# A change to a kernel

A Trainium2 kernel in raw Bass. Each change is traced through the code before it is run; then its result is given, and at the end why.

## The inputs

From the reference program:

~~~python
kernel_name = 'mk_decoder_preln_d2_seqx_r8_f06bf8'
~~~

The reference program's inputs, by name, type and shape:

~~~text
x: float32 [4, 256, 128]
ctx_1024: float32 [4, 256, 128]
fside_BxSx4_0: float32 [4, 256, 4]
L0_attn_A: float32 [128, 128]
L0_attn_Bm: float32 [128, 128]
L0_attn_W_imp: float32 [128, 128]
L0_attn_W_ctx: float32 [128, 128]
L0_xattn_Wq: float32 [128, 128]
L0_xattn_bq: float32 [128]
L0_xattn_Wk: float32 [128, 128]
L0_xattn_bk: float32 [128]
L0_xattn_Wv: float32 [128, 128]
L0_xattn_bv: float32 [128]
L0_xattn_Wo: float32 [128, 128]
L0_xattn_bo: float32 [128]
L0_ffn_gate_w: float32 [128, 8]
L0_ffn_w1: float32 [8, 128, 512]
L0_ffn_w2: float32 [8, 512, 128]
L1_attn_w_q: float32 [128, 128]
L1_attn_w_k: float32 [128, 128]
L1_attn_w_v: float32 [128, 128]
L1_attn_w_o: float32 [128, 128]
L1_xattn_Wq: float32 [1024, 128]
L1_xattn_bq: float32 [1024]
L1_xattn_Wk: float32 [1024, 128]
L1_xattn_bk: float32 [1024]
L1_xattn_Wv: float32 [1024, 128]
L1_xattn_bv: float32 [1024]
L1_xattn_Wo: float32 [128, 1024]
L1_xattn_bo: float32 [128]
L1_xattn_Wg: float32 [16, 8]
L1_xattn_bg: float32 [16]
L1_ffn_weight: float32 [128, 128]
L1_ffn_aux_weight1: float32 [128, 128]
L1_ffn_aux_weight2: float32 [128, 128]
L1_ffn_bias: float32 [128]
~~~

## The kernel

This version passes the check below. Parts that the changes do not touch are left out, as marked.

~~~python
from contextlib import ExitStack
import concourse.bass as bass
import numpy as np
from concourse import mybir
F32 = mybir.dt.float32
BF16 = mybir.dt.bfloat16
I32 = mybir.dt.int32
ALU = mybir.AluOpType
ACT = mybir.ActivationFunctionType
AX_X = mybir.AxisListType.X
B, S, D = 4, 256, 128
T = B * S
P = 128
NT = T // P
KB = S // P
H = 16
# ... lines 17 to 20 left out
E, F = 8, 512
FC = F // P
DK = 64
# ... lines 24 to 32 left out
def columns(parts):
    at, out = 0, {}
# ... lines 35 to 42 left out
class Parts:
    pass
class Link:
    def __init__(self, eng, sem, before=0):
        self.eng, self.sem, self.n = eng, sem, before
    def __call__(self, ins):
        self.n += 1
        ins.then_inc(self.sem, 1)
        self.eng.wait_ge(self.sem, self.n)
def half(t4):
    return slice(t4 * 512, t4 * 512 + 512)
def tile(t):
    return slice(t * P, t * P + P)
# ... lines 56 to 62 left out
def norm_vector(dve, k, s):
    step = Link(dve, s.norm_step, s.nth * NORM_STEPS)
    for t in range(NT):
        ins = dve.bn_stats(k.stats[:, t, :], k.x[:, t, :])
    step(ins)
    for t in range(NT):
        ins = dve.bn_aggr(k.mv[:, t, :], k.stats[:, t, :])
# ... lines 70 to 73 left out
    for _ in range(3):
        step(dve.tensor_tensor(k.newton[:, :], k.rstd[:, :], k.rstd[:, :], ALU.mult))
        step(dve.scalar_tensor_tensor(out=k.newton[:, :], in0=k.newton[:, :], scalar=-0.5, in1=k.var[:, :],
                                      op0=ALU.mult, op1=ALU.mult))
        step(dve.scalar_tensor_tensor(out=k.rstd[:, :], in0=k.newton[:, :], scalar=1.5, in1=k.rstd[:, :],
                                      op0=ALU.add, op1=ALU.mult))
    for t in range(NT):
        dve.tensor_scalar(k.z[:, t, :], k.x[:, t, :], k.mv[:, t, 0:1], k.rstd[:, t:t + 1],
                          ALU.subtract, ALU.mult).then_inc(s.z_ready, 1)
# ... lines 83 to 94 left out
def load_phase(nc, k, ins):
    with nc.Block() as block:
        @block.sync
        def _(sp):
            sp.dma_start(k.x[:, :, :], ins["x"].rearrange("(t p) d -> p t d", p=P)).then_inc(k.x_loaded, 16)
# ... lines 100 to 105 stand in the diff
            act.wait_ge(k.const_loaded, 16)
# ... lines 107 to 114 stand in the diff
    power_act = k.sem("scan_power_T_copied")
    level_done = [k.sem(f"scan_level_done_{i}") for i in range(2)]
    copied = [k.sem(f"scan_copied_{i}") for i in range(2)]
    out_ready = k.sem("scan_out_ready")
    W = k.w
# ... lines 120 to 153 stand in the diff
            norm_tensor(pe, k, s)
            pe.wait_ge(k.weights_loaded, 16)
            def square(level):
                if level > 1:
                    pe.wait_ge(power_dve, level - 1)
                    pe.wait_ge(power_act, level - 1)
                pe.matmul(k.ps[:, 6, 0:P], power(level - 1, 1), power(level - 1, 0), start=True, stop=True)
                pe.matmul(k.ps[:, 7, 0:P], power(level - 1, 0), power(level - 1, 1), start=True,
                          stop=True).then_inc(power_step, 1)
            for level in range(1, LEVELS):
                square(level)
# ... lines 165 to 168 left out
            pe.wait_ge(power_dve, LEVELS - 1)
            for level in range(LEVELS):
                shift = 1 << level
                for i in range(2):
                    pe.wait_ge(copied[i], level + 1)
                    for b in range(2):
                        at = b * S
# ... lines 176 to 179 left out
            for i in range(2):
                pe.wait_ge(copied[i], LEVELS + 1)
# ... lines 182 to 188 left out
class Ring:
# ... lines 190 to 192 left out
        self.at = {item: n for n, item in enumerate(self.steps)}
# ... lines 194 to 201 left out
    def wait_read(self, eng, item, of=None):
# ... lines 203 to 206 left out
    def wait_ready(self, eng, item):
        eng.wait_ge(self.ready, self.at[item] + 1)
# ... lines 209 to 256 left out
def narrow_buffers(nc, k, ctx, sublayer):
    def sb(name, shape, dt=F32):
        return ctx.enter_context(nc.sbuf_tensor(f"{sublayer}_{name}", shape, dt))
# ... lines 260 to 282 left out
    step = Link(pool, s.prep)
# ... lines 284 to 302 left out
    for at in HIGH_AT[which]:
        src = heads_of(n.full[which], i).unsqueeze(2).broadcast_to([P, 4 * H, at[1], HD])
        ins = act.activation(segments(n, which, i, at), src, ACT.Copy)
# ... lines 306 to 308 left out
    for at in MIDDLE_AT[which]:
        src = heads_of(n.full[which], i).unsqueeze(2).broadcast_to([P, 4 * H, at[1], HD])
        ins = act.activation(segments(n, which, i, at), src, ACT.Copy)
# ... lines 312 to 321 left out
def narrow_tensor(pe, k, n, s, kinds):
    for item in s.plan:
# ... lines 324 to 345 left out
        elif kind == "X":
            j, kb = item[2:4]
            s.turned.wait_read(pe, ("M", b))
            for i in range(2):
                h = G * j + 2 * item[4] + i
                at = k.ps[:, bank, i * S:i * S + S]
# ... lines 352 to 355 left out
        elif kind == "P":
# ... lines 357 to 361 left out
            at = kb * S if kinds == 2 else 0
# ... lines 363 to 376 left out
def narrow_scalar(act, k, n, s, scale):
    for item in s.plan:
# ... lines 379 to 385 left out
        elif kind == "X":
# ... lines 387 to 391 left out
            act.activation(n.e[:, r % 4, 2 * item[4]:2 * item[4] + 2, :].rearrange("p g c -> p (g c)"),
                           k.ps[:, s.scoresT.place(item), :], ACT.Exp, scale=scale).then_inc(s.scoresT.freed["act"], 1)
            if kind == "X" and item[2:] == (0, 0, 0) and n.gaps:
                act.wait_ge(s.gap_ready, b + 1)
                gap = n.mw[:, KB * b:KB * b + KB, :, :]
                act.activation(gap, gap, ACT.Exp, scale=scale).then_inc(s.gap_exp, 1)
def narrow_vector(dve, k, n, s, kinds):
    top = Link(dve, s.top_step)
    step = Link(dve, s.mix_step)
    def split_top(b):
# ... lines 402 to 408 left out
        dve.tensor_tensor(part(2), rest, part(1), ALU.subtract).then_inc(s.top_ready, 1)
# ... lines 410 to 414 left out
    def mix(b, i, bank):
        t = KB * b + i
        if kinds == 1:
# ... lines 418 to 420 left out
            ins = dve.tensor_tensor(n.att[:, t, :].rearrange("p (a h c) -> p a h c", h=G, c=HD), o[:, :, :, 0:HD],
# ... lines 422 to 437 left out
        for kd in range(2):
            ins = dve.tensor_tensor(n.tmp[:, kd, :, :, :], o[:, :, kd, :, 0:HD],
                                    grouped(n.mt[:, kd, :]).unsqueeze(3).broadcast_to([P, NG, G, HD]), ALU.mult)
        step(ins)
        dve.tensor_tensor(n.att[:, t, :].rearrange("p (a h c) -> p a h c", h=G, c=HD), n.tmp[:, 0, :, :, :],
                          n.tmp[:, 1, :, :, :], ALU.add).then_inc(s.turned.freed["dve"], 1)
# ... lines 444 to 495 left out
def copy_values(dve, k, n, s, bank, before, bias):
    for i in range(2):
# ... lines 498 to 502 left out
        else:
            ins = dve.tensor_tensor(dst, src, k.rows[:, ROW_AT[bias]].rearrange("p (h c) -> p h c", c=HD)
                                    .unsqueeze(1).broadcast_to([P, 4, H, HD]), ALU.add)
# ... lines 506 to 511 left out
def cross_phase(nc, k):
    s = narrow_sems(k, "cross")
    W = k.w
    with ExitStack() as ctx:
        n = narrow_buffers(nc, k, ctx, "cross")
        n.gaps = True
        block = ctx.enter_context(nc.Block())
        @block.gpsimd
        def _(pool):
# ... lines 521 to 527 stand in the diff
                    "p (t d) -> p t d", d=D), row_over_tiles(k, "b" + which + "0", 4), ALU.add)\
                   .then_inc(s.full_ready[which], 1)
            for i in range(2):
                full("k", 2, 0, i)
            norm_vector(dve, k, s)
# ... lines 533 to 539 left out
            dve.tensor_tensor(k.x[:, :, :], k.x[:, :, :], row_over_tiles(k, "bo0", NT), ALU.add).then_inc(s.bias_added, 1)
# ... lines 541 to 545 left out
        @block.scalar
        def _(act):
            act.wait_ge(s.prep, PREPARED)
            split_scalar_high(act, n, s, "k", 0)
            split_scalar_high(act, n, s, "k", 1)
            norm_scalar(act, k, s)
            split_scalar_middle(act, n, s, "k", 0)
            split_scalar(act, n, s, "q", 0)
            split_scalar_middle(act, n, s, "k", 1)
            split_scalar(act, n, s, "q", 1)
            narrow_scalar(act, k, n, s, HD ** -0.5)
            project_scalar(act, k, s)
        @block.tensor
        def _(pe):
            pe.wait_ge(k.ctx_loaded, 16)
            project_in(pe, k, s, 2, k.ctxT, W["wk0"])
            project_in(pe, k, s, 4, k.ctxT, W["wv0"])
            norm_tensor(pe, k, s)
            wait_zT(pe, s)
            project_in(pe, k, s, 6, k.zT, W["wq0"])
            pe.wait_ge(s.full_ready["q"], 2)
            pe.wait_ge(s.full_ready["k"], 2)
            pe.wait_ge(s.v_copied, 2)
            narrow_tensor(pe, k, n, s, 2)
            project_tensor(pe, k, s, n.att, W["wo0"])
def moe_phase(nc, k, ins):
# ... lines 572 to 581 left out
    with ExitStack() as ctx:
        def sb(name, shape):
            return ctx.enter_context(nc.sbuf_tensor(name, shape, F32))
# ... lines 585 to 593 left out
        block = ctx.enter_context(nc.Block())
        @block.sync
        def _(sp):
            sp.dma_start(w1[:, :, :], ins["w1"].rearrange("e d f -> d e f")).then_inc(loaded, 16)
            sp.dma_start(w2[:, :, :, :], ins["w2"].rearrange("e (c p) d -> p e c d", p=P)).then_inc(loaded, 16)
        @block.vector
        def _(dve):
# ... lines 601 to 617 left out
            dve.tensor_tensor(c3[:, :], c2[:, :], c1[:, :], ALU.subtract).then_inc(gap_ready, 1)
# ... lines 619 to 624 left out
            for e in range(E):
                for t in range(NT):
# ... lines 627 to 629 left out
                    dve.scalar_tensor_tensor(out=k.x[:, t, :], in0=k.ps[:, 2 * (e % 2) + t // 4, tile(t % 4)],
                                             scalar=comb[:, t, e:e + 1], in1=k.x[:, t, :], op0=ALU.mult,
                                             op1=ALU.add).then_inc(added, 1)
        @block.scalar
        def _(act):
            norm_scalar(act, k, s)
            act.wait_ge(gap_ready, 1)
            act.activation(c4[:, :], c3[:, :], ACT.Exp).then_inc(gap_exp, 1)
            for i in range(E * 2 * FC):
                e, c, part = i // (2 * FC), i // 2 % FC, i % 2
                act.wait_ge(hidden_ready, i + 1)
                if e >= 2:
                    act.wait_ge(expert_ready, (e - 1) * NT)
                act.activation(h[:, e % 2, c, half(part)], k.ps[:, 4 + i % 4, :], ACT.Gelu_apprx_tanh)\
                   .then_inc(gelu_done, 1)
        @block.tensor
        def _(pe):
# ... lines 647 to 674 left out
def rotary_phase(nc, k):
# ... lines 676 to 678 left out
    with ExitStack() as ctx:
        n = narrow_buffers(nc, k, ctx, "rotary")
        n.gaps = False
        block = ctx.enter_context(nc.Block())
        @block.gpsimd
        def _(pool):
            narrow_prepare(pool, n, s)
        @block.vector
        def _(dve):
            step = Link(dve, rope_step)
            def rope(bank, i, which, before):
                dve.wait_ge(s.proj_ready, before + i + 1)
                src = k.ps[:, bank + i, :].rearrange("p (b c) -> p b c", b=2)
                pairs = k.ps[:, bank + i, :].rearrange("p (b c two) -> p b c two", b=2, two=2)
# ... lines 693 to 697 left out
                for even in range(2):
                    ins = dve.tensor_tensor(by_sin.rearrange("p (b c two) -> p b c two", b=2, two=2)[:, :, :, even],
# ... lines 700 to 702 left out
                dve.tensor_tensor(n.full[which][:, 4 * i:4 * i + 4, :].rearrange("p t c -> p (t c)"), by_cos, by_sin,
                                  ALU.add).then_inc(s.full_ready[which], 1)
# ... lines 705 to 718 left out
        @block.scalar
        def _(act):
            norm_scalar(act, k, s)
            act.wait_ge(s.prep, PREPARED)
            for i in range(2):
                split_scalar_high(act, n, s, "q", i)
                split_scalar_high(act, n, s, "k", i)
                split_scalar_middle(act, n, s, "q", i)
                split_scalar_middle(act, n, s, "k", i)
            narrow_scalar(act, k, n, s, HD ** -0.5)
            project_scalar(act, k, s)
        @block.tensor
        def _(pe):
            norm_tensor(pe, k, s)
            wait_zT(pe, s)
            project_in(pe, k, s, 2, k.zT, W["wq1"])
            project_in(pe, k, s, 4, k.zT, W["wk1"])
            project_in(pe, k, s, 6, k.zT, W["wv1"])
            pe.wait_ge(s.full_ready["q"], 2)
            pe.wait_ge(s.full_ready["k"], 2)
# ... lines 739 to 883 stand in the diff
        front = ([("K", b, j) for j in range(2)] + [("Q", b, j) for j in range(2)] + [("V", b, j) for j in range(2)]
                 if b < B else [])
        late = [("G", b - 1, 1, j) for j in range(NQ // 2)] if b else []
        while front or late:
            if front:
# ... lines 889 to 891 left out
        sc = [("S", b, i, j) for i in range(KB) for j in range(4)] if b < B else []
# ... lines 893 to 901 left out
        if b < B:
# ... lines 903 to 909 left out
def box_phase(nc, k, ins):
    s = norm_sems(k, "box")
# ... lines 912 to 934 left out
    with ExitStack() as ctx:
        def sb(name, shape, dt=F32):
            return ctx.enter_context(nc.sbuf_tensor(name, shape, dt))
# ... lines 938 to 946 left out
        pairs = sb("box_pairs", [P, 2, NQ, P])
# ... lines 948 to 952 left out
        block = ctx.enter_context(nc.Block())
        r5 = slice(RPAIR, RPAIR + RSUM)
        rows = RPAIR + RSUM
# ... lines 956 to 958 left out
        def _(sp):
            sp.dma_start(wide[:, :], ins["wide"]).then_inc(k.wide_loaded, 16)
            sp.dma_start(sums[0:RPAIR, :, :].rearrange("p (n q) h -> p n (q h)", q=QG),
                         ins["wg_rows"].unsqueeze(1).broadcast_to([RPAIR, NQ, H * QG])).then_inc(sums_loaded, 16)
            sp.wait_ge(k.pairs_stored, 16 * NT)
            for u in range(B * KB):
                b, kb = u // KB, u % KB
                if u >= 2:
                    sp.wait_ge(g_ready, (u - 1) * NQ // 2)
                for f in range(NPAIR):
                    sp.dma_start(pairs[QG * f:QG * f + QG, u % 2, :, :],
                                 k.pairs[b, f, :, kb * P:kb * P + P].rearrange("(n q) m -> q n m", q=QG))\
                      .then_inc(pairs_loaded[u % 2], 16)
                sp.dma_start(pairs[r5, u % 2, :, :], k.size_waves[r5, 0, b * S + kb * P:b * S + kb * P + P].unsqueeze(1)
                             .broadcast_to([RSUM, NQ, P])).then_inc(pairs_loaded[u % 2], 16)
        @block.gpsimd
        def _(pool):
            pool.memset(v2[:, :, :, :, DK:U], 1.0).then_inc(prep, 1)
            pool.wait_ge(prep, 1)
            pool.memset(top3[:, :, :], 0.0).then_inc(prep, 1)
            pool.wait_ge(prep, 2)
            pool.memset(q2[DK:P, :, 0, :], 0.0).then_inc(prep, 1)
            pool.wait_ge(prep, 3)
            pool.memset(q2[0:DK, :, 1, :], 0.0).then_inc(prep, 1)
# ... lines 983 to 988 stand in the diff
                for i in range(KB):
# ... lines 990 to 996 stand in the diff
                    pool.wait_ge(sums_ready, KB * b + i + 1)
        @block.tensor
        def _(pe):
            norm_tensor(pe, k, s)
# ... lines 1001 to 1006 left out
            for item in plan:
# ... lines 1008 to 1032 left out
                elif kind == "X":
                    wait_freed(("M", b))
                    for j in range(4):
                        h = 4 * item[3] + j
                        at = k.ps[:, bank + j // 2, j % 2 * S:j % 2 * S + S]
# ... lines 1038 to 1040 left out
                elif kind == "G":
                    n = g_at[item]
                    u = KB * b + item[2]
                    pe.wait_ge(pairs_loaded[u % 2], 16 * (NPAIR + 1) * (u // 2 + 1))
# ... lines 1045 to 1052 left out
                elif kind == "P":
                    n = pv_at[item]
                    pe.wait_ge(g_used, (b + 1) * NQ)
# ... lines 1056 to 1077 left out
        def _(act):
            norm_scalar(act, k, s)
            for item in plan:
                kind, b = item[:2]
                if SLOT_USERS.get(kind) != "act":
                    continue
                act.wait_ge(slot_ready, slot_at[item] + 1)
                bank = slot(item)
                if kind == "K":
                    for j in range(4):
                        c = 4 * item[2] + j
                        ins_ = act.activation(k2[:, c, :], k.ps[:, bank + j // 2, j % 2 * S:j % 2 * S + S], ACT.Identity,
                                              bias=k.w["bk2"][:, c:c + 1])
                elif kind == "X":
                    ins_ = act.activation(
                        e[:, (KB * b + item[2]) % 3, :, 4 * item[3]:4 * item[3] + 4].rearrange("p q h -> p h q"),
                        k.ps[:, bank:bank + 2, :].rearrange("p a (h q) -> p (a h) q", h=2), ACT.Exp, scale=DK ** -0.5)
                else:
                    ins_ = act.activation(attT[:, :, :].rearrange("p (a c) t -> p a (c t)", a=2),
                                          k.ps[:, bank:bank + 2, :], ACT.Copy)
                ins_.then_inc(slot_freed["act"], 1)
        @block.vector
        def _(dve):
# ... lines 1101 to 1105 left out
            dve.tensor_tensor(k.x[:, :, :], k.x[:, :, :], row_over_tiles(k, "bo2", NT), ALU.add).then_inc(x_step, 1)
            dve.wait_ge(x_step, 1)
            for item in plan:
# ... lines 1109 to 1113 left out
                if kind == "Q":
                    for j in range(4):
                        c = 4 * item[2] + j
                        for side in range(2):
                            r = slice(DK * side, DK * side + DK)
                            ins_ = dve.tensor_scalar(q2[r, c, side, :], k.ps[r, bank + j // 2, j % 2 * S:j % 2 * S + S],
                                                     k.w["bq2"][r, c:c + 1], None, ALU.add)
                elif kind == "V":
                    ins_ = dve.tensor_tensor(v2[:, b % 2, item[2], :, 0:DK],
                                             k.ps[:, bank:bank + 2, :].rearrange("p a (h c) -> p (a h) c", c=DK),
                                             k.rows[:, ROW_AT["bv2"]].rearrange("p (h c) -> p h c", c=DK), ALU.add)
                elif kind == "S":
                    t = KB * b + item[2]
                    ins_ = dve.tensor_reduce(top[:, t, 4 * item[3]:4 * item[3] + 4],
                                             k.ps[:, bank:bank + 2, :].rearrange("p a (h c) -> p (a h) c", c=S), AX_X,
                                             ALU.max)
                elif kind == "M":
                    ins_ = dve.tensor_copy(top3T[:, :], k.ps[:, bank, :].bitcast(BF16)[:, 0:S])
                elif kind == "O":
                    t = KB * b + item[2]
                    ins_ = dve.tensor_tensor(k.x[:, t, :], k.x[:, t, :], k.ps[:, bank, 0:D], ALU.add)
                elif kind == "G":
# ... lines 1136 to 1139 left out
                    dve.scalar_tensor_tensor(out=part, in0=k.ps[:, 4 + n % 2, :], scalar=1e-6, in1=part, op0=ALU.max,
                                             op1=ALU.mult).then_inc(g_used, 1)
                elif kind == "P":
# ... lines 1143 to 1149 left out
                    pvl(dve.reciprocal(rden[:, n % 2, 0:m], o[:, :, DK]))
                    dve.tensor_tensor(att[:, item[2], heads[0]:heads[0] + m, :], o[:, :, 0:DK],
                                      rden[:, n % 2, 0:m].unsqueeze(2).broadcast_to([P, m, DK]), ALU.mult).then_inc(pv_used, 1)
                if SLOT_USERS.get(kind) == "dve":
                    ins_.then_inc(slot_freed["dve"], 1)
                if kind == "S" and item[2:] == (KB - 1, 3):
# ... lines 1156 to 1162 left out
                    split(dve.tensor_tensor(rest[:, :, :], m2, part(0), ALU.subtract))
                    split(dve.tensor_copy(part(1), rest[:, :, :]))
                    dve.tensor_tensor(part(2), rest[:, :, :], part(1), ALU.subtract).then_inc(max_split, 1)
                    dve.wait_ge(max_split, b + 1)
def box_arrays(a):
    boxes = a["fside_BxSx4_0"].reshape(T, 4)
    lo_x, lo_y, hi_x, hi_y = boxes.T
# ... lines 1170 to 1189 stand in the diff
    s = norm_sems(k, "chain")
    turned = [k.sem(f"chain_product_{i}") for i in range(2)]
    copied_lo = k.sem("chain_copied_lo")
    copied_hi = k.sem("chain_copied_hi")
    last_ready = k.sem("chain_last_ready")
# ... lines 1195 to 1197 left out
    with ExitStack() as ctx:
        a = ctx.enter_context(nc.sbuf_tensor("chain_a", [P, T], F32))
        b = ctx.enter_context(nc.sbuf_tensor("chain_b", [P, T], F32))
        block = ctx.enter_context(nc.Block())
        bufs = (a, b)
        @block.vector
        def _(dve):
            norm_vector(dve, k, s)
            for j in range(2):
                dve.wait_ge(turned[0], j + 1)
                dve.tensor_copy(bufs[j][:, half(0)], k.ps[:, 2 + 2 * j, :]).then_inc(copied_lo, 1)
            for i in range(2):
                dve.wait_ge(last_ready, i + 1)
                dve.tensor_tensor(k.z[:, 4 * i:4 * i + 4, :], k.ps[:, 6 + i, :].rearrange("p (t d) -> p t d", d=D),
                                  row_over_tiles(k, "ffn_b", 4), ALU.add).then_inc(biased, 1)
            for i in range(2):
                dve.wait_ge(tanh_done, i + 1)
                dve.tensor_tensor(k.x[:, 4 * i:4 * i + 4, :], k.x[:, 4 * i:4 * i + 4, :],
                                  k.z[:, 4 * i:4 * i + 4, :], ALU.add).then_inc(k.x_final, 1)
        @block.scalar
        def _(act):
            norm_scalar(act, k, s)
            for j in range(2):
                act.wait_ge(turned[1], j + 1)
                act.activation(bufs[j][:, half(1)], k.ps[:, 3 + 2 * j, :], ACT.Copy).then_inc(copied_hi, 1)
            for i in range(2):
                act.wait_ge(biased, i + 1)
                act.activation(k.z[:, 4 * i:4 * i + 4, :], k.z[:, 4 * i:4 * i + 4, :], ACT.Tanh).then_inc(tanh_done, 1)
        @block.tensor
        def _(pe):
            norm_tensor(pe, k, s)
            wait_zT(pe, s)
            for i in range(2):
                pe.matmul(k.ps[:, 2 + i, :], W["ffn1"], k.zT[:, half(i)], start=True, stop=True).then_inc(turned[i], 1)
            for i in range(2):
                pe.wait_ge((copied_lo, copied_hi)[i], 1)
                pe.matmul(k.ps[:, 4 + i, :], W["ffn2"], a[:, half(i)], start=True, stop=True).then_inc(turned[i], 1)
            for i in range(2):
                pe.wait_ge((copied_lo, copied_hi)[i], 2)
                for t in range(4):
                    mm = pe.matmul(k.ps[:, 6 + i, tile(t)], b[:, tile(4 * i + t)], W["ffn3"], start=True, stop=True)
                mm.then_inc(last_ready, 1)
def store_phase(nc, k, out):
    stored = k.sem("stored")
    with nc.Block() as block:
        @block.sync
        def _(sp):
            sp.dma_start(out.rearrange("(t p) d -> p t d", p=P), k.x[:, :, :]).then_inc(stored, 16)
            sp.wait_ge(stored, 16)
def decoder(nc, ins, out):
    with ExitStack() as ctx:
        def sb(name, shape, dt=F32):
            return ctx.enter_context(nc.sbuf_tensor(name, shape, dt))
        k = Parts()
        k.sem = lambda name: ctx.enter_context(nc.semaphore(name))
        k.ps = ctx.enter_context(nc.psum_tensor("ps", [P, 8, 512], F32))
        k.norms = 0
        k.norm_sems = [k.sem(f"norm_{n}") for n in ("step", "z_ready", "zT_in_psum", "zT_lo", "zT_hi")]
# ... lines 1256 to 1263 left out
        k.newton = sb("newton", [P, NT])
        k.const = sb("const", [P, CONST_COLS])
        k.ident = k.const[:, CONST_AT["ident"]]
        k.identb = sb("identb", [P, P], BF16)
        k.minus = sb("minus", [P, KB * H, P], BF16)
# ... lines 1269 to 1278 stand in the diff
        k.ctx_loaded = k.sem("ctx_loaded")
        k.rows_loaded = k.sem("rows_loaded")
# ... lines 1281 to 1288 stand in the diff
        if STOP >= 4: box_phase(nc, k, ins)
        if STOP >= 5: chain_phase(nc, k)
        store_phase(nc, k, out)
STOP = 5
def kernel(**inputs):
    import concourse.bacc as _bacc
    from concourse.bass_utils import run_bass_kernel_spmd as _run
    a = {n: np.asarray(v) for n, v in inputs.items()}
    pos = np.arange(S, dtype=np.float32)[:, None] * np.power(np.float32(10000.0), np.float32(2.0) * np.arange(
        HD // 2, dtype=np.float32) / np.float32(HD))[None, :]
    cos = np.tile(np.repeat(np.cos(pos), 2, 1), (1, H)).astype(np.float32)
    sin = np.tile(np.stack([-np.sin(pos), np.sin(pos)], -1).reshape(S, HD), (1, H)).astype(np.float32)
    minus = np.zeros((P, KB * H), np.float32)
    for part in range(3):
        minus[KB * H * part:KB * H * (part + 1)] = -np.eye(KB * H, dtype=np.float32)
    parts = {
# ... lines 1305 to 1310 left out
        "bq2": a["L1_xattn_bq"].reshape(NC, P).T, "bk2": a["L1_xattn_bk"].reshape(NC, P).T,
        "wq2": a["L1_xattn_Wq"].T, "wk2": a["L1_xattn_Wk"].T, "wv2": a["L1_xattn_Wv"].T,
        "wo2": a["L1_xattn_Wo"].T.reshape(NC, P, D).transpose(1, 0, 2).reshape(P, NC * D),
# ... lines 1314 to 1317 left out
        "rank": np.tile(np.arange(E, 0, -1, dtype=np.float32), (P, 1)),
    }
    def pack(names, axis=1):
        return np.ascontiguousarray(np.concatenate([parts[n] for n, _ in names], axis))
# ... lines 1322 to 1328 left out
    ins = {n: nc.dram_tensor(f"in_{n}", v.shape, mybir.dt.from_np(v.dtype), kind="ExternalInput").ap()
# ... lines 1330 to 1334 left out
~~~

## The check

Each version is built for the chip and then run in the instruction-level simulator with its race detector on. The run must end, and the outputs must be finite and agree with the reference within bounds. A version can fail by a data race, a semaphore race, a deadlock, NaN or inf, wrong values, a read of memory that it has not written, or a refusal by the build. The simulator fills memory that was never written with NaN and refuses most reads of bytes that still belong to an earlier tile. The race detector takes semaphore waits and drains, with what follows from them, as order. Queue order serves between TensorE's matmuls and transposes, except in the row-tile case below; on another engine it does not order a compute instruction's write after an earlier compute instruction's read, whatever the distance. It also counts as data races, when nothing orders them, two engines on one PSUM bank and 32-partition quadrant, reads included; two matmuls from different row tiles of one tiling mode into one bank and quadrant; and two Pool instructions in which different Q7 cores both read or both write the same 16 partitions, the cores being counted from each operand's start partition. A wait on an engine's compute instruction covers its earlier compute instructions. Most reads of SBUF or PSUM bytes last written under another tensor's name are refused, padding included.

## Change 1, to the kernel above

~~~diff
--- before.py
+++ after.py
@@ -100,6 +100,7 @@
             sp.dma_start(k.const[:, :], ins["const"]).then_inc(k.const_loaded, 16)
             sp.dma_start(k.weights[:, :], ins["weights"]).then_inc(k.weights_loaded, 16)
             sp.dma_start(k.ctxT[:, :], ins["ctx_T"]).then_inc(k.ctx_loaded, 16)
+            sp.dma_start(k.box5[R5, :, :], ins["box5"]).then_inc(k.rows_loaded, 16)
             sp.dma_start(k.rows[:, :], ins["rows"].partition_broadcast(P)).then_inc(k.rows_loaded, 16)
         @block.scalar
         def _(act):
@@ -107,8 +108,162 @@
             act.activation(k.identb[:, :], k.ident, ACT.Copy)
             act.activation(k.minus[:, :, :], k.const[:, CONST_AT["minus"]].unsqueeze(2).broadcast_to([P, KB * H, P]),
                            ACT.Copy)
+QG = 16
+NQ = S // QG
+NPAIR = 4
+RPAIR = NPAIR * QG
+RSUM = 5
+ROUND = 1.5 * 2.0 ** 23
+TWO_PI_HI = 6.28125
+TWO_PI_LO = float(2.0 * np.pi - 6.28125)
+BELOW_PI = 3.1415925
+SIZE_CUT = 8
+SIZE_ROWS = RSUM * SIZE_CUT
+FORMS = 2
+U = DK + 1
+def box_prep_buffers(nc, k, ctx):
+    def sb(name, shape):
+        return ctx.enter_context(nc.sbuf_tensor(name, shape, F32))
+    p = Parts()
+    p.rows = sb("box_rows", [P, 4, T])
+    p.own = sb("box_own", [P, NT, 4])
+    p.ckey = sb("box_centre_key", [P, 2, T])
+    p.cown = sb("box_centre_own", [P, NT, 2])
+    p.size = sb("box_size_own", [P, NT, 2])
+    p.d = sb("box_distance", [P, NT, 2, S])
+    p.turns = sb("box_turns_of", [P, NT, 2, S])
+    p.feat = sb("box_feat", [P, NT, NPAIR, S])
+    p.ends = sb("box_ends", [P, 2, T // SIZE_CUT])
+    p.angle5 = sb("box_size_angles", [P, T // SIZE_CUT])
+    p.turns5 = sb("box_size_turns", [P, T // SIZE_CUT])
+    p.phase5 = sb("box_size_phase", [P, 2])
+    p.inputs = k.sem("box_inputs")
+    p.size_inputs = k.sem("box_size_inputs")
+    p.centre_step = k.sem("box_centre_step")
+    p.apart = k.sem("box_apart")
+    p.absolute = k.sem("box_absolute")
+    p.clipped = k.sem("box_clipped")
+    p.logged = k.sem("box_logged")
+    p.turns_step = k.sem("box_turns_step")
+    p.turns_ready = k.sem("box_turns")
+    p.angle_step = k.sem("box_angle_step")
+    p.angle_ready = k.sem("box_angle_ready")
+    p.sine_done = k.sem("box_sine_done")
+    p.half_sine_step = k.sem("box_half_sine_step")
+    p.half_sine = k.sem("box_half_sine")
+    p.features = k.sem("box_features")
+    p.size_step = k.sem("box_size_step")
+    p.size_log = k.sem("box_size_log")
+    p.size_sine = k.sem("box_size_sine")
+    return p
+def box_tiles(a, b):
+    return a[:, KB * b:KB * b + KB, :, :].rearrange("p t c m -> p (t c m)")
+def box_centres_vector(dve, p):
+    step = Link(dve, p.centre_step)
+    dve.wait_ge(p.inputs, 32)
+    step(dve.tensor_tensor(p.ckey[:, :, :], p.rows[:, 0:2, :], p.rows[:, 2:4, :], ALU.add))
+    step(dve.tensor_scalar(p.ckey[:, :, :], p.ckey[:, :, :], 0.5, None, ALU.mult))
+    step(dve.tensor_tensor(p.cown[:, :, :], p.own[:, :, 0:2], p.own[:, :, 2:4], ALU.add))
+    step(dve.tensor_scalar(p.cown[:, :, :], p.cown[:, :, :], 0.5, None, ALU.mult))
+    step(dve.tensor_tensor(p.size[:, :, :], p.own[:, :, 2:4], p.own[:, :, 0:2], ALU.subtract))
+    step(dve.tensor_scalar(p.size[:, :, :], p.size[:, :, :], 1.0, None, ALU.add))
+    step(dve.reciprocal(p.size[:, :, :], p.size[:, :, :]))
+def box_apart_vector(dve, p, b):
+    for t in range(KB * b, KB * b + KB):
+        for c in range(2):
+            ins = dve.tensor_scalar(p.d[:, t, c, :], p.ckey[:, c, b * S:b * S + S], p.cown[:, t, c:c + 1], None,
+                                    ALU.subtract)
+    ins.then_inc(p.apart, 1)
+def box_clip_vector(dve, p, b):
+    dve.wait_ge(p.absolute, b + 1)
+    dve.tensor_scalar(box_tiles(p.d, b), box_tiles(p.d, b), 1e-3, None, ALU.max).then_inc(p.clipped, 1)
+def box_angle_vector(dve, p, b):
+    angle = Link(dve, p.angle_step, 2 * b)
+    y, n = box_tiles(p.d, b), box_tiles(p.turns, b)
+    dve.wait_ge(p.turns_ready, b + 1)
+    angle(dve.scalar_tensor_tensor(out=y, in0=n, scalar=-TWO_PI_HI, in1=y, op0=ALU.mult, op1=ALU.add))
+    angle(dve.scalar_tensor_tensor(out=y, in0=n, scalar=-TWO_PI_LO, in1=y, op0=ALU.mult, op1=ALU.add))
+    dve.tensor_scalar(y, y, BELOW_PI, -BELOW_PI, ALU.min, ALU.max).then_inc(p.angle_ready, 1)
+def box_cosine_vector(dve, p, b):
+    dve.wait_ge(p.half_sine, b + 1)
+    dve.tensor_scalar(p.feat[:, KB * b:KB * b + KB, 2:4, :], p.turns[:, KB * b:KB * b + KB, :, :], -2.0, 1.0,
+                      ALU.mult, ALU.add).then_inc(p.features, 1)
+SIZE_STEPS = 2
+R5 = slice(RPAIR, RPAIR + RSUM)
+ALL5 = slice(0, FORMS * SIZE_ROWS)
+def box_sizes_vector(dve, p):
+    dve.wait_ge(p.size_inputs, 32)
+    five = Link(dve, p.size_step)
+    y = p.angle5[ALL5, :]
+    five(dve.tensor_tensor(y, p.ends[ALL5, 0, :], p.ends[ALL5, 1, :], ALU.subtract))
+    five(dve.tensor_scalar(y, y, 1.0, None, ALU.add))
+def box_size_angles_vector(dve, p):
+    dve.wait_ge(p.size_log, 1)
+    five = Link(dve, p.size_step, SIZE_STEPS)
+    y, n = p.angle5[ALL5, :], p.turns5[ALL5, :]
+    quarter, phase = p.phase5[ALL5, 0:1], p.phase5[ALL5, 1:2]
+    five(dve.tensor_scalar(y, y, 100.0, None, ALU.mult))
+    five(dve.tensor_scalar(n, y, float(1 / (2 * np.pi)), quarter, ALU.mult, ALU.add))
+    five(dve.tensor_scalar(n, n, ROUND, None, ALU.add))
+    five(dve.tensor_scalar(n, n, ROUND, None, ALU.subtract))
+    five(dve.scalar_tensor_tensor(out=y, in0=n, scalar=-TWO_PI_HI, in1=y, op0=ALU.mult, op1=ALU.add))
+    five(dve.scalar_tensor_tensor(out=y, in0=n, scalar=-TWO_PI_LO, in1=y, op0=ALU.mult, op1=ALU.add))
+    five(dve.tensor_scalar(y, y, phase, BELOW_PI, ALU.add, ALU.min))
+    five(dve.tensor_scalar(y, y, -BELOW_PI, None, ALU.max))
+SIZE_ANGLE_STEPS = 8
+def box_absolute_scalar(act, p, b):
+    act.wait_ge(p.apart, b + 1)
+    for t in range(KB * b, KB * b + KB):
+        for c in range(2):
+            ins = act.activation(p.d[:, t, c, :], p.d[:, t, c, :], ACT.Abs, scale=p.size[:, t, c:c + 1])
+    ins.then_inc(p.absolute, 1)
+def box_size_log_scalar(act, p):
+    act.wait_ge(p.size_step, SIZE_STEPS)
+    act.activation(p.angle5[ALL5, :], p.angle5[ALL5, :], ACT.Ln).then_inc(p.size_log, 1)
+def box_log_scalar(act, p, b):
+    act.wait_ge(p.clipped, b + 1)
+    act.activation(box_tiles(p.d, b), box_tiles(p.d, b), ACT.Ln).then_inc(p.logged, 1)
+def box_size_sine_scalar(act, p):
+    act.wait_ge(p.size_step, SIZE_STEPS + SIZE_ANGLE_STEPS)
+    act.activation(p.turns5[ALL5, :], p.angle5[ALL5, :], ACT.Sin).then_inc(p.size_sine, 1)
+def box_sine_scalar(act, p, b):
+    act.wait_ge(p.angle_ready, b + 1)
+    act.activation(box_tiles(p.turns, b), box_tiles(p.d, b), ACT.Sin, scale=0.5).then_inc(p.half_sine_step, 1)
+    act.activation(p.feat[:, KB * b:KB * b + KB, 0:2, :], p.d[:, KB * b:KB * b + KB, :, :], ACT.Sin)\
+       .then_inc(p.sine_done, 1)
+    act.wait_ge(p.half_sine_step, b + 1)
+    act.activation(box_tiles(p.turns, b), box_tiles(p.turns, b), ACT.Square).then_inc(p.half_sine, 1)
+def box_turns_pool(pool, p, b):
+    step = Link(pool, p.turns_step, 2 * b)
+    pool.wait_ge(p.logged, b + 1)
+    y, n = box_tiles(p.d, b), box_tiles(p.turns, b)
+    step(pool.tensor_scalar(y, y, 100.0, None, ALU.mult))
+    step(pool.tensor_scalar(n, y, float(1 / (2 * np.pi)), ROUND, ALU.mult, ALU.add))
+    pool.tensor_scalar(n, n, ROUND, None, ALU.subtract).then_inc(p.turns_ready, 1)
+def box_load_sync(sp, k, p, ins):
+    sp.dma_start(p.rows[:, :, :], ins["box_rows"].partition_broadcast(P)).then_inc(p.inputs, 16)
+    sp.dma_start(p.own[:, :, :], ins["boxes"].rearrange("(t p) c -> p t c", p=P)).then_inc(p.inputs, 16)
+    sp.dma_start(p.ends[ALL5, :, :], ins["box_ends"]).then_inc(p.size_inputs, 16)
+    sp.dma_start(p.phase5[ALL5, :], ins["box_phase"]).then_inc(p.size_inputs, 16)
+def box_store_sync(sp, k, p):
+    for b in range(B):
+        if b == 1:
+            sp.wait_ge(p.size_sine, 1)
+            for form in range(FORMS):
+                at = SIZE_ROWS * form
+                for r in range(RSUM):
+                    sp.dma_start(k.size_waves[RPAIR + r:RPAIR + r + 1, form, :],
+                                 p.turns5[at + SIZE_CUT * r:at + SIZE_CUT * (r + 1), :]).then_inc(k.waves_stored, 16)
+        sp.wait_ge(p.sine_done, b + 1)
+        sp.wait_ge(p.features, b + 1)
+        for t in range(KB * b, KB * b + KB):
+            i = t % KB
+            sp.dma_start(k.pairs[b, :, i * P:i * P + P, :].rearrange("f q m -> q f m"), p.feat[:, t, :, :])\
+              .then_inc(k.pairs_stored, 16)
+    sp.wait_ge(k.waves_stored, 16 * FORMS * RSUM)
+    sp.wait_ge(k.pairs_stored, 16 * NT)
 LEVELS = S.bit_length() - 1
-def scan_phase(nc, k):
+def scan_phase(nc, k, ins):
     s = norm_sems(k, "scan")
     power_step = k.sem("scan_power_in_psum")
     power_dve = k.sem("scan_power_copied")
@@ -120,34 +275,71 @@
     with ExitStack() as ctx:
         powers = ctx.enter_context(nc.sbuf_tensor("powers", [P, LEVELS, 2, P], F32))
         hs = ctx.enter_context(nc.sbuf_tensor("scan_h", [P, T], F32))
+        box = box_prep_buffers(nc, k, ctx)
         block = ctx.enter_context(nc.Block())
         def power(level, transposed):
             if level == 0:
                 return W["A_T" if transposed else "A"]
             return powers[:, level, transposed, :]
+        @block.sync
+        def _(sp):
+            box_load_sync(sp, k, box, ins)
+            box_store_sync(sp, k, box)
+        @block.gpsimd
+        def _(pool):
+            for b in range(B):
+                box_turns_pool(pool, box, b)
         @block.vector
         def _(dve):
             dve.wait_ge(k.x_loaded, 16)
             norm_vector(dve, k, s)
+            box_centres_vector(dve, box)
+            box_apart_vector(dve, box, 0)
             for level in range(1, LEVELS):
                 dve.wait_ge(power_step, level)
                 dve.tensor_copy(powers[:, level, 0, :], k.ps[:, 6, 0:P]).then_inc(power_dve, 1)
+                if level < B:
+                    box_apart_vector(dve, box, level)
+                elif level == B:
+                    box_sizes_vector(dve, box)
             for level in range(LEVELS + 1):
                 dve.wait_ge(level_done[0], level + 1)
                 dve.tensor_copy(hs[:, half(0)], k.ps[:, 2, :]).then_inc(copied[0], 1)
+                if level < 2:
+                    box_clip_vector(dve, box, 2 * level)
+                    box_clip_vector(dve, box, 2 * level + 1)
+                if level == 2:
+                    box_size_angles_vector(dve, box)
+                if level >= 3 and level - 3 < B:
+                    box_angle_vector(dve, box, level - 3)
+                if level >= 6:
+                    box_cosine_vector(dve, box, level - 6)
             dve.wait_ge(out_ready, 1)
             dve.tensor_tensor(k.x[:, 0:4, :], k.x[:, 0:4, :], k.ps[:, 4, :].rearrange("p (t d) -> p t d", d=D), ALU.add)
             dve.wait_ge(out_ready, 2)
             dve.tensor_tensor(k.x[:, 4:8, :], k.x[:, 4:8, :], k.ps[:, 5, :].rearrange("p (t d) -> p t d", d=D), ALU.add)
+            for b in range(LEVELS + 1 - 6, B):
+                box_cosine_vector(dve, box, b)
         @block.scalar
         def _(act):
             norm_scalar(act, k, s)
             for level in range(1, LEVELS):
                 act.wait_ge(power_step, level)
                 act.activation(powers[:, level, 1, :], k.ps[:, 7, 0:P], ACT.Copy).then_inc(power_act, 1)
+                if level <= B:
+                    box_absolute_scalar(act, box, level - 1)
+                elif level == B + 1:
+                    box_size_log_scalar(act, box)
             for level in range(LEVELS + 1):
                 act.wait_ge(level_done[1], level + 1)
                 act.activation(hs[:, half(1)], k.ps[:, 3, :], ACT.Copy).then_inc(copied[1], 1)
+                if level < 2:
+                    box_log_scalar(act, box, 2 * level)
+                    box_log_scalar(act, box, 2 * level + 1)
+                if level == 3:
+                    box_size_sine_scalar(act, box)
+                if level >= 5:
+                    box_sine_scalar(act, box, level - 5)
         @block.tensor
         def _(pe):
             pe.wait_ge(k.const_loaded, 16)
@@ -521,7 +713,7 @@
             narrow_prepare(pool, n, s)
         @block.vector
         def _(dve):
-            dve.wait_ge(k.rows_loaded, 16)
+            dve.wait_ge(k.rows_loaded, 32)
             def full(which, bank, before, i):
                 dve.wait_ge(s.proj_ready, before + i + 1)
                 dve.tensor_tensor(n.full[which][:, 4 * i:4 * i + 4, :], k.ps[:, bank + i, :].rearrange(
@@ -739,145 +931,6 @@
             pe.wait_ge(s.v_copied, 2)
             narrow_tensor(pe, k, n, s, 1)
             project_tensor(pe, k, s, n.att, W["wo1"])
-QG = 16
-NQ = S // QG
-NPAIR = 4
-RPAIR = NPAIR * QG
-RSUM = 5
-ROUND = 1.5 * 2.0 ** 23
-TWO_PI_HI = 6.28125
-TWO_PI_LO = float(2.0 * np.pi - 6.28125)
-BELOW_PI = 3.1415925
-U = DK + 1
-def box_prep_phase(nc, k, ins):
-    box_in = k.sem("box_inputs")
-    centre_step = k.sem("box_centre_step")
-    apart = k.sem("box_apart")
-    absolute = k.sem("box_absolute")
-    clipped = k.sem("box_clipped")
-    logged = k.sem("box_logged")
-    turns_ready = k.sem("box_turns")
-    angle_step = k.sem("box_angle_step")
-    angle_ready = k.sem("box_angle_ready")
-    sine_done = k.sem("box_sine_done")
-    half_sine_step = k.sem("box_half_sine_step")
-    half_sine = k.sem("box_half_sine")
-    features = k.sem("box_features")
-    size_step = k.sem("box_size_step")
-    size_ready = k.sem("box_size_ready")
-    size_log = k.sem("box_size_log")
-    size_angle = k.sem("box_size_angle")
-    size_sine = k.sem("box_size_sine")
-    with ExitStack() as ctx:
-        def sb(name, shape):
-            return ctx.enter_context(nc.sbuf_tensor(name, shape, F32))
-        rows = sb("box_rows", [P, 4, T])
-        own = sb("box_own", [P, NT, 4])
-        ckey = sb("box_centre_key", [P, 2, T])
-        cown = sb("box_centre_own", [P, NT, 2])
-        size = sb("box_size_own", [P, NT, 2])
-        d = sb("box_distance", [P, NT, 2, S])
-        turns = sb("box_turns_of", [P, NT, 2, S])
-        feat = sb("box_feat", [P, NT, NPAIR, S])
-        ends = sb("box_ends", [P, 2, T])
-        y5 = sb("box_y5", [P, 2, T])
-        t5 = sb("box_t5", [P, 2, T])
-        block = ctx.enter_context(nc.Block())
-        r5 = slice(RPAIR, RPAIR + RSUM)
-        @block.sync
-        def _(sp):
-            sp.dma_start(rows[:, :, :], ins["box_rows"].partition_broadcast(P)).then_inc(box_in, 16)
-            sp.dma_start(own[:, :, :], ins["boxes"].rearrange("(t p) c -> p t c", p=P)).then_inc(box_in, 16)
-            sp.dma_start(ends[r5, :, :], ins["box_ends"]).then_inc(box_in, 16)
-            sp.dma_start(k.box5[r5, :], ins["box5"]).then_inc(box_in, 16)
-            for t in range(NT):
-                b, i = t // KB, t % KB
-                sp.wait_ge(sine_done, b + 1)
-                sp.wait_ge(features, b + 1)
-                sp.dma_start(k.pairs[b, :, i * P:i * P + P, :].rearrange("f q m -> q f m"), feat[:, t, :, :])\
-                  .then_inc(k.pairs_stored, 16)
-            sp.wait_ge(k.pairs_stored, 16 * NT)
-        @block.vector
-        def _(dve):
-            step = Link(dve, centre_step)
-            dve.wait_ge(box_in, 64)
-            step(dve.tensor_tensor(ckey[:, :, :], rows[:, 0:2, :], rows[:, 2:4, :], ALU.add))
-            step(dve.tensor_scalar(ckey[:, :, :], ckey[:, :, :], 0.5, None, ALU.mult))
-            step(dve.tensor_tensor(cown[:, :, :], own[:, :, 0:2], own[:, :, 2:4], ALU.add))
-            step(dve.tensor_scalar(cown[:, :, :], cown[:, :, :], 0.5, None, ALU.mult))
-            step(dve.tensor_tensor(size[:, :, :], own[:, :, 2:4], own[:, :, 0:2], ALU.subtract))
-            step(dve.tensor_scalar(size[:, :, :], size[:, :, :], 1.0, None, ALU.add))
-            step(dve.reciprocal(size[:, :, :], size[:, :, :]))
-            for b in range(B):
-                for t in range(KB * b, KB * b + KB):
-                    for c in range(2):
-                        ins_ = dve.tensor_scalar(d[:, t, c, :], ckey[:, c, b * S:b * S + S], cown[:, t, c:c + 1],
-                                                 None, ALU.subtract)
-                ins_.then_inc(apart, 1)
-            five = Link(dve, size_step)
-            five(dve.tensor_tensor(y5[r5, 0, :], ends[r5, 0, :], ends[r5, 1, :], ALU.subtract))
-            dve.tensor_scalar(y5[r5, 0, :], y5[r5, 0, :], 1.0, None, ALU.add).then_inc(size_ready, 1)
-            for b in range(B):
-                dve.wait_ge(absolute, b + 1)
-                dve.tensor_scalar(d[:, 2 * b:2 * b + 2, :, :], d[:, 2 * b:2 * b + 2, :, :], 1e-3, None, ALU.max)\
-                   .then_inc(clipped, 1)
-            dve.wait_ge(size_log, 1)
-            five(dve.tensor_scalar(y5[r5, 0, :], y5[r5, 0, :], 100.0, None, ALU.mult))
-            for form in range(2):
-                quarter, phase = k.box5[r5, 2 * form:2 * form + 1], k.box5[r5, 2 * form + 1:2 * form + 2]
-                five(dve.tensor_scalar(t5[r5, form, :], y5[r5, 0, :], float(1 / (2 * np.pi)), quarter, ALU.mult, ALU.add))
-                five(dve.tensor_scalar(t5[r5, form, :], t5[r5, form, :], ROUND, None, ALU.add))
-                five(dve.tensor_scalar(t5[r5, form, :], t5[r5, form, :], ROUND, None, ALU.subtract))
-                five(dve.scalar_tensor_tensor(out=y5[r5, 1, :], in0=t5[r5, form, :], scalar=-TWO_PI_HI,
-                                              in1=y5[r5, 0, :], op0=ALU.mult, op1=ALU.add))
-                five(dve.scalar_tensor_tensor(out=t5[r5, form, :], in0=t5[r5, form, :], scalar=-TWO_PI_LO,
-                                              in1=y5[r5, 1, :], op0=ALU.mult, op1=ALU.add))
-                five(dve.tensor_scalar(t5[r5, form, :], t5[r5, form, :], phase, BELOW_PI, ALU.add, ALU.min))
-                dve.tensor_scalar(t5[r5, form, :], t5[r5, form, :], -BELOW_PI, None, ALU.max).then_inc(size_angle, 1)
-            angle = Link(dve, angle_step)
-            for b in range(B):
-                y, n = d[:, 2 * b:2 * b + 2, :, :], turns[:, 2 * b:2 * b + 2, :, :]
-                y, n = (v.rearrange("p t c m -> p (t c m)") for v in (y, n))
-                dve.wait_ge(turns_ready, b + 1)
-                angle(dve.scalar_tensor_tensor(out=y, in0=n, scalar=-TWO_PI_HI, in1=y, op0=ALU.mult, op1=ALU.add))
-                angle(dve.scalar_tensor_tensor(out=y, in0=n, scalar=-TWO_PI_LO, in1=y, op0=ALU.mult, op1=ALU.add))
-                dve.tensor_scalar(y, y, BELOW_PI, -BELOW_PI, ALU.min, ALU.max).then_inc(angle_ready, 1)
-            for b in range(B):
-                dve.wait_ge(half_sine, b + 1)
-                dve.tensor_scalar(feat[:, 2 * b:2 * b + 2, 2:4, :], turns[:, 2 * b:2 * b + 2, :, :], -2.0, 1.0,
-                                  ALU.mult, ALU.add).then_inc(features, 1)
-        @block.gpsimd
-        def _(pool):
-            step = Link(pool, k.sem("box_pool_step"))
-            for b in range(B):
-                pool.wait_ge(logged, b + 1)
-                y, n = d[:, 2 * b:2 * b + 2, :, :], turns[:, 2 * b:2 * b + 2, :, :]
-                step(pool.tensor_scalar(y, y, 100.0, None, ALU.mult))
-                step(pool.tensor_scalar(n, y, float(1 / (2 * np.pi)), ROUND, ALU.mult, ALU.add))
-                pool.tensor_scalar(n, n, ROUND, None, ALU.subtract).then_inc(turns_ready, 1)
-        @block.scalar
-        def _(act):
-            for b in range(B):
-                act.wait_ge(apart, b + 1)
-                for t in range(KB * b, KB * b + KB):
-                    for c in range(2):
-                        ins_ = act.activation(d[:, t, c, :], d[:, t, c, :], ACT.Abs, scale=size[:, t, c:c + 1])
-                ins_.then_inc(absolute, 1)
-            act.wait_ge(size_ready, 1)
-            act.activation(y5[r5, 0, :], y5[r5, 0, :], ACT.Ln).then_inc(size_log, 1)
-            for b in range(B):
-                act.wait_ge(clipped, b + 1)
-                act.activation(d[:, 2 * b:2 * b + 2, :, :], d[:, 2 * b:2 * b + 2, :, :], ACT.Ln).then_inc(logged, 1)
-            for form in range(2):
-                act.wait_ge(size_angle, form + 1)
-                act.activation(k.size_waves[r5, form, :], t5[r5, form, :], ACT.Sin).then_inc(size_sine, 1)
-            for b in range(B):
-                angle, n = d[:, 2 * b:2 * b + 2, :, :], turns[:, 2 * b:2 * b + 2, :, :]
-                act.wait_ge(angle_ready, b + 1)
-                act.activation(n, angle, ACT.Sin, scale=0.5).then_inc(half_sine_step, 1)
-                act.activation(feat[:, 2 * b:2 * b + 2, 0:2, :], angle, ACT.Sin).then_inc(sine_done, 1)
-                act.wait_ge(half_sine_step, b + 1)
-                act.activation(n, n, ACT.Square).then_inc(half_sine, 1)
 def box_plan():
     plan = []
     for b in range(B + 1):
@@ -983,6 +1036,7 @@
             pool.wait_ge(prep, 4)
             step = Link(pool, sums_step)
             full = [RSUM, P, H]
+            pool.wait_ge(k.rows_loaded, 32)
             for b in range(B):
                 if b >= 1:
                     pool.wait_ge(g_ready, b * NQ)
@@ -990,7 +1044,7 @@
                     for form, dst in ((0, sums[r5, tile(i), :]), (1, sums2[r5, :, :])):
                         step(pool.tensor_tensor(dst, k.size_waves[r5, form, b * S + i * P:b * S + i * P + P]
                                                 .unsqueeze(2).broadcast_to(full),
-                                                k.box5[r5, 4 + H * form:4 + H * form + H].unsqueeze(1)
+                                                k.box5[r5, form, :].unsqueeze(1)
                                                 .broadcast_to(full), ALU.mult))
                     pool.tensor_tensor(sums[r5, tile(i), :], sums[r5, tile(i), :], sums2[r5, :, :], ALU.add)\
                         .then_inc(sums_ready, 1)
@@ -1170,20 +1224,20 @@
     zero = np.zeros(T, np.float32)
     wg, bg = a["L1_xattn_Wg"], a["L1_xattn_bg"]
     quarters = np.array([[0.25, 0.0, 0.25, 0.0, 0.25], [0.0, -0.25, 0.0, -0.25, 0.25]], np.float32)
-    box5 = np.zeros((RSUM, 4 + 2 * H), np.float32)
-    for form in range(2):
-        box5[:, 2 * form] = quarters[form]
-        box5[:, 2 * form + 1] = quarters[form] * np.float32(2 * np.pi)
-    box5[0:2, 4:4 + H], box5[2:4, 4:4 + H] = wg[:, 6], wg[:, 7]
-    box5[0:2, 4 + H:], box5[2:4, 4 + H:], box5[4, 4 + H:] = wg[:, 2], wg[:, 3], bg
+    box_phase = np.repeat(np.stack([quarters, quarters * np.float32(2 * np.pi)], -1).reshape(FORMS * RSUM, 2),
+                          SIZE_CUT, 0)
+    box5 = np.zeros((RSUM, FORMS, H), np.float32)
+    box5[0:2, 0], box5[2:4, 0] = wg[:, 6], wg[:, 7]
+    box5[0:2, 1], box5[2:4, 1], box5[4, 1] = wg[:, 2], wg[:, 3], bg
+    ends = np.stack([np.stack([hi_x, hi_x, hi_y, hi_y, zero]), np.stack([lo_x, lo_x, lo_y, lo_y, zero])], 1)
+    ends = ends.reshape(RSUM, 2, SIZE_CUT, T // SIZE_CUT).transpose(0, 2, 1, 3).reshape(SIZE_ROWS, 2, T // SIZE_CUT)
     wg_rows = np.zeros((NPAIR, QG, QG, H), np.float32)
     for f, col in enumerate((0, 1, 4, 5)):
         for q in range(QG):
             wg_rows[f, q, q, :] = wg[:, col]
     return {
         "boxes": boxes, "box_rows": np.ascontiguousarray(boxes.T), "box5": box5,
-        "box_ends": np.ascontiguousarray(np.stack([np.stack([hi_x, hi_x, hi_y, hi_y, zero]),
-                                                   np.stack([lo_x, lo_x, lo_y, lo_y, zero])], 1)),
+        "box_ends": np.ascontiguousarray(np.tile(ends, (FORMS, 1, 1))), "box_phase": box_phase,
         "wg_rows": wg_rows.reshape(RPAIR, H * QG),
     }
 def chain_phase(nc, k):
@@ -1269,10 +1323,11 @@
         k.weights = sb("weights", [P, W_COLS])
         k.w = {n: k.weights[:, c] for n, c in W_AT.items()}
         k.rows = sb("rows", [P, ROW_COLS])
-        k.box5 = sb("box5", [P, 4 + 2 * H])
+        k.box5 = sb("box5", [P, FORMS, H])
         k.size_waves = sb("size_waves", [P, 2, T])
         k.pairs = nc.dram_tensor("pair_features", (B, NPAIR, S, S), F32).ap()
         k.pairs_stored = k.sem("box_pairs_stored")
+        k.waves_stored = k.sem("box_waves_stored")
         k.x_loaded = k.sem("x_loaded")
         k.const_loaded = k.sem("const_loaded")
         k.weights_loaded = k.sem("weights_loaded")
@@ -1281,8 +1336,7 @@
         k.wide_loaded = k.sem("wide_loaded")
         k.x_final = k.sem("x_final")
         load_phase(nc, k, ins)
-        if STOP >= 4: box_prep_phase(nc, k, ins)
-        scan_phase(nc, k)
+        scan_phase(nc, k, ins)
         if STOP >= 1: cross_phase(nc, k)
         if STOP >= 2: moe_phase(nc, k, ins)
         if STOP >= 3: rotary_phase(nc, k)
~~~

### Trace

1. Hunks in order.
 - `load_phase`: a DMA into `k.box5[R5]`, +16 on `k.rows_loaded`.
 - New constants and box helper functions, with buffers `box_*`, 15 semaphores in `Parts`, and `k.waves_stored`.
 - `scan_phase`: allocates these buffers, adds sync and gpsimd programs, and interleaves box work on vector and scalar.
 - `cross_phase`: the `rows_loaded` wait goes from 16 to 32.
 - `box_prep_phase` is removed.
 - `box_phase`: pool waits `rows_loaded` 32 and indexes `k.box5[r5, form, :]`.
 - `box_arrays`: new layouts for `box5`, `box_ends`, `box_phase`.
 - `decoder`: `k.box5` is `[P, 2, 16]`, and the call list changes.

2. Shared count on `rows_loaded`. Two DMAs add 16 each, so 32 is the total. The printed waiters, `dve.wait_ge(k.rows_loaded, 32)` and the pool wait, ask for all of it. The Trainium skill on DMA says partial counts from DMAs sharing a semaphore tell nothing about either one; a wait for the full total avoids that. `p.inputs` 32, `p.size_inputs` 32, `k.waves_stored` 16*2*5 = 160 and `k.pairs_stored` 16*8 = 128 are likewise totals.

3. Space. New box buffers per partition: 16384 + 128 + 8192 + 64 + 64 + 16384 + 16384 + 32768 + 1024 + 512 + 512 + 8 = 92424 bytes. With `powers` 8192 and `scan_h` 4096 that is 104712. The removed phase held 90368 + 3*8192 = 114944 beside the same globals, and `box5` shrinks from 144 to 128 bytes. The peak here falls. Semaphores: three leave (`box_pool_step`, `box_size_ready`, `box_size_angle`) and three come (`box_turns_step`, `box_size_inputs`, `box_waves_stored`).

4. Host arrays. `ends` is (5,2,1024), reshaped to (5,2,8,128), transposed to (5,8,2,128), then (40,2,128), and tiled to (80,2,128). Row = 40*form + 8*r + cut. `box_phase` is (2,5,2), then (10,2), repeated 8 times to (80,2), with the same row order. `ALL5` = 0:80, and both DMAs match in shape. Row r=4 gives 0-0+1 = 1 and Ln 0, so its sine is that of the quarter phase, 1, as in the removed code. `box5` (5,2,16) matches `k.box5[R5, :, :]`; form 0 takes columns 6 and 7, form 1 columns 2, 3 and the bias, as before.

5. Size chain. `box_sizes_vector` makes size_step 1, 2. ACT `Ln` waits 2 and writes `angle5` in place. DVE waits size_log 1 and its Link starts at 2. Steps: mult, n, round add, round subtract, two scalar_tensor_tensor, phase/min, max, which is 8, ending at 10. ACT waits 2+8 = 10 before Sin writes `turns5`. Every DVE step is waited on, so neither the read-after-write nor the write-after-read on `turns5` is left to the queue.

6. Does the wave store put bytes in the right rows? For form 1, r 4: source `turns5[72:80, :]` is 8*128 = 1024 elements, and destination `size_waves[68:69, 1, :]` is 1024. Row-major order joins cut 0..7 into T. For form 0, r 0: source 0:8, destination row 64. All five rows and both forms are written. Partitions lie on dim 0 on both sides. The two shapes are [1,1024] and [8,128]; equal element counts, but whether the builder insists on equal shapes is not printed and the Trainium skill does not say. This stays a residual risk.

7. First scan loop, levels 1..7. DVE before it: centres, apart 0. Level 1: copy, power_dve 1, apart→2; level 3: apart→4; level 4: sizes. ACT level 1: copy, power_act 1, waits apart 1; level 4 waits apart 4, which DVE level 3 supplies; level 5 (= B+1) waits size_step 2, from DVE level 4. The increments PE needs precede each added wait at that level, and PE never waits on box semaphores. No cycle.

8. Second loop, levels 0..8. DVE level 0: copied, clips 0 and 1 (absolute 1, 2 came from the first ACT loop); level 1: clips 2 and 3. ACT level 0: logs 0 and 1; level 1: logs 2 and 3. Pool then turns b=0..3. DVE level 2 waits size_log, already given. DVE level 3..6: angles 0..3. ACT level 3: size sine. ACT level 5..8: sines 0..3, each needing angle_ready b+1 from DVE level 3+b. DVE level 6: angle 3, then cosine 0 needing half_sine 1 from ACT level 5; level 8: cosine 2 from ACT level 7. The tail `range(3, 4)` runs cosine 3, needing half_sine 4 from ACT level 8. `copied[0]` reaches 9 before those waits, so the output matmuls are not held back by them.

9. Per-batch data order. Could ACT read `size` too early? `apart` follows waited centre steps, so it covers `size`. `d[b]`: DVE, ACT Abs, DVE max, ACT Ln, Pool, DVE angle, ACT Sin; each hop has its own wait at b+1. `turns[b]`: Pool writes it, DVE angle reads it, and ACT Sin overwrites after angle_ready, which covers DVE's earlier reads. The Square waits half_sine_step b+1. Pool's Link starts at 2*b and steps twice; DVE's `angle_step` does the same. For b=3 the values are 7 and 8. Cosine reads `turns` after half_sine, and the store waits sine_done and features.

10. Engine legality. Pool touches only SBUF, with every operand from partition 0, so each core keeps its own partitions. The 80-partition operands all start at 0, so two-input DVE operations and pointer scalars share a start quadrant; the hazard named by the Trainium skill's Vector page does not arise. In `box_phase` the pool operands start at 64, and `[5,16]` unsqueezed broadcasts to [5,128,16].

11. Removed waits. `box_in` 64 covered `box5`; now the pool waits 32. `size_waves` was written by ACT before a Block end; now it is written by DMA, and sync waits 160 before leaving the block, so the later Pool and DMA reads follow through the block boundary. The same wait protects `turns5` from reuse, and `pairs_stored` 128 protects `feat`. In the scan, DVE waits x_loaded, PE waits const and weights, and cross waits ctx_loaded, so losing the earlier phase's time exposes no printed load. Left-out lines carry the `ins` dictionary's assembly.

12. Store order on sync: b=0 waits sine_done 1 and features 1; b=1 waits size_sine 1, already given at ACT level 3. No engine waits for sync inside the block, so nothing closes on it.

13. Weighing. No fault follows from the printed lines. The riskiest new access is Pool's read of `k.size_waves`, now filled by ten DMAs of unlike shape; `sp.wait_ge(k.waves_stored, 16 * FORMS * RSUM)` closes its order. A builder refusal over the shapes is the remaining doubt. A pass is expected.

Verdict before the run: it passes the check (chance of passing: 84 in 100).

### Result

The version passed the check.

## Why change 1 passed

A near version failed with a semaphore race:

~~~text
SemaphoreRace: The program ends on core 0 but no engine of the core is ordered after these semaphore increments. Wait for each on core 0 before the program ends (a plain Pool drain also waits for Pool's own DMAs):
  semaphore $111 rows_loaded: SP (I-56) (incremented it to 16), SP (I-57) (incremented it to 32)
~~~

From that version to this one:

~~~diff
--- before.py
+++ after.py
@@ -311,6 +311,6 @@
                 if level == 2:
                     box_size_angles_vector(dve, box)
-                if level >= 4 and level - 4 < B:
-                    box_angle_vector(dve, box, level - 4)
+                if level >= 3 and level - 3 < B:
+                    box_angle_vector(dve, box, level - 3)
                 if level >= 6:
                     box_cosine_vector(dve, box, level - 6)
@@ -1344,5 +1344,5 @@
         if STOP >= 5: chain_phase(nc, k)
         store_phase(nc, k, out)
-STOP = 0
+STOP = 5
 def kernel(**inputs):
     import concourse.bacc as _bacc
~~~

The change adds a second DMA on `k.rows_loaded`: `sp.dma_start(k.box5[R5, :, :], ins["box5"])`, beside the one that fills `k.rows`. Each adds 16, so only 32 says that both landed. The printed waits for it stand in later phases: `dve.wait_ge(k.rows_loaded, 32)` in `cross_phase` and `pool.wait_ge(k.rows_loaded, 32)` in `box_phase`. They order the reads of both buffers and also put an engine after both increments before the program ends.

The near version had `STOP = 0`, so `if STOP >= 1: cross_phase(nc, k)` and the `STOP >= 4` box phase were not emitted. Both loads stayed, and the message reports "incremented it to 16" and "incremented it to 32" with no engine ordered after them. `STOP = 5` restores the waits. The rule, that some engine of the core must be ordered after a DMA's increment before the program ends, comes from the message.

The other differing line moves `box_angle_vector` one level earlier. Its `dve.wait_ge(p.turns_ready, b + 1)` keeps the order at either level, and the message does not concern it. By the printed lines `ctx_loaded` is also waited on only in `cross_phase`, yet the message omits it; those lines do not explain why.

On a chip. No chip run of this version is shown, and a pass in the simulator leaves that open.

The trace in hindsight. The forecast was right. Step 2 decided it, matching total 32 to both waits, though it did not ask whether those phases are emitted. Step 1, "15 semaphores in `Parts`": there are 18. Step 8, "`copied[0]` reaches 9 before those waits": at the cosine waits of levels 6, 7 and 8 it is 7, 8 and 9, so only the waits of level 8 and the tail come after 9; no cycle arises. Step 12, "No engine waits for sync inside the block": DVE waits `p.inputs` 32 and `p.size_inputs` 32, but sync issues those loads before any wait of its own. The pass settles step 6's doubt about the [1,1024] and [8,128] shapes. Step 11's block-boundary order is assumed, not printed.

To carry over. When a load is added to a shared DMA semaphore, check that every consumer is ordered after the loads it reads, which it is if it waits for the new full total, or is ordered after another engine's wait for it, or counts the loads it reads while each increment left out of its count is ordered after its wait or after the increments it counts; and check that some engine is ordered after every increment before the program ends, here by a wait for the full total in a phase that is really emitted.
